# A change to a kernel

A Trainium2 kernel in raw Bass. Each change is traced through the code before it is run; then its result is given, and at the end why.

## The inputs

From the reference program:

~~~python
kernel_name = 'mk_flamingo_gated_d4_seqx_r8_73b3b2'
~~~

The reference program's inputs, by name, type and shape:

~~~text
x: float32 [8, 128, 512]
ctx_4096: float32 [8, 128, 512]
mask_Bx1x4096_ff1: float32 [8, 1, 512]
g_xattn: float32 [4]
g_ffn: float32 [4]
L0_xattn_Wq: float32 [64, 128]
L0_xattn_bq: float32 [64]
L0_xattn_Wk: float32 [64, 128]
L0_xattn_bk: float32 [64]
L0_xattn_Wv: float32 [64, 128]
L0_xattn_bv: float32 [64]
L0_xattn_Wo: float32 [128, 64]
L0_xattn_bo: float32 [128]
L0_ffn_w1: float32 [1376, 512]
L0_ffn_w2: float32 [1376, 512]
L0_ffn_w3: float32 [512, 1376]
L1_ffn_W_org: float32 [512, 512]
L1_ffn_lora_down: float32 [8, 512, 64]
L1_ffn_lora_up: float32 [8, 64, 512]
L1_ffn_lora_keys: float32 [8, 128]
L1_ffn_Wq: float32 [128, 512]
L2_xattn_Wq: float32 [1536, 512]
L2_xattn_Wk: float32 [384, 512]
L2_xattn_Wv: float32 [384, 512]
L2_xattn_Wo: float32 [512, 1536]
L2_ffn_W_base: float32 [512, 512]
L2_ffn_b_base: float32 [512]
L2_ffn_W_router: float32 [8, 512]
L2_ffn_A: float32 [8, 16, 512]
L2_ffn_B: float32 [8, 512, 16]
L3_xattn_wq: float32 [512, 512]
L3_xattn_wk: float32 [128, 512]
L3_xattn_wv: float32 [128, 512]
L3_xattn_wo: float32 [512, 512]
L3_xattn_ln_w: float32 [512]
L3_ffn_w_gate: float32 [1376, 512]
L3_ffn_w_up: float32 [1376, 512]
L3_ffn_w_down: float32 [512, 1376]
~~~

## The kernel

This version passes the check below. Parts that the changes do not touch are left out, as marked.

~~~python
from contextlib import ExitStack
import numpy as np
import concourse.bass as bass
from concourse import mybir
F32 = mybir.dt.float32
F16 = mybir.dt.float16
BF16 = mybir.dt.bfloat16
U32 = mybir.dt.uint32
ALU = mybir.AluOpType
ACT = mybir.ActivationFunctionType
AX = mybir.AxisListType
P = 128
NB = 8
D = 512
KT = D // P
EPS = 1e-5
def after(eng, sem, value):
    eng.wait_ge(sem, value)
    if not isinstance(value, int):
        eng.sem_inc(PASSED[str(eng.engine)], 1)
# ... lines 21 to 25 left out
        sb = self.sb
# ... lines 27 to 51 left out
    def sb(self, name, shape, dt=F32, ctx=None):
        return (ctx or self.ctx).enter_context(self.nc.sbuf_tensor(name, shape, dt))
    def sem(self, name, ctx=None):
        if ctx is None:
            return self.ctx.enter_context(self.nc.semaphore(name))
        self.stage_sems.append(self.nc.alloc_semaphore(name=name))
        return self.stage_sems[-1]
# ... lines 59 to 73 left out
def layernorm_all(chip, tag, transposed, loads=None, rms=False, prepare=None, scratch=None):
    nc = chip.nc
    sem, base = chip.ln_sems, dict(chip.ln_counts)
# ... lines 77 to 79 left out
    with ExitStack() as ctx:
        if transposed:
            hn = scratch if scratch is not None else chip.sb("ln_h" + tag, [P, 2, D], F32, ctx)
            ps = ctx.enter_context(nc.psum_tensor("ln_ps" + tag, [P, 2, D], F32))
# ... lines 84 to 86 left out
                def _(sp):
                    for dst, src, landed in loads:
                        sp.dma_start(dst, src).then_inc(landed, 16)
# ... lines 90 to 125 left out
            def _(pool):
                pool.wait_ge(sem["meanvar_ready"], base["meanvar_ready"] + NB + 1)
                nc.gpsimd.tensor_tensor(rstd[:], mv[:, :, 1], chip.ln_mhalf[:], ALU.pow)\
                  .then_inc(sem["rstd_ready"], 1)
                if rms:
                    pool.wait_ge(sem["meanvar_ready"], base["meanvar_ready"] + NB + 3)
                    nc.gpsimd.tensor_tensor(chip.ln_rms[:], mv[:, :, 1], chip.ln_mhalf[:], ALU.pow)\
                      .then_inc(sem["rstd_ready"], 1)
                if prepare:
                    prepare(pool)
# ... lines 136 to 154 left out
                def _(act):
                    with act.Fori(0, NB // 2) as pair:
                        for u in range(2):
                            b = pair * 2 + u
                            after(act, sem["transposed"], b + (base["transposed"] + 1))
                            nc.scalar.copy(h_t[:, :, bass.ds(b * P, P)],
                                           ps[:, u, :].rearrange("p (k t) -> p k t", k=KT))\
                              .then_inc(sem["stored"], 1)
# ... lines 163 to 171 left out
    def __init__(self, chip, sem, name="next"):
# ... lines 173 to 204 left out
def l0_attention(chip):
    nc, a = chip.nc, chip.args
    h_n = chip.hall[:, :].rearrange("p (b n) -> p b n", b=NB)
    with ExitStack() as ctx:
        sb = lambda n, s, d=F32: chip.sb("a0_" + n, s, d, ctx)
        sem = lambda n: chip.sem("a0_" + n, ctx)
        ps = lambda n, s, d=F32: ctx.enter_context(nc.psum_tensor("a0_" + n, s, d))
# ... lines 212 to 226 left out
        raw = sb("raw", [P, 2, D])
# ... lines 228 to 239 left out
        pproj, psa, pst = ps("proj", [P, D]), ps("sa", [P, 2, D]), ps("st", [P, 2, D])
# ... lines 241 to 282 left out
        spread = lambda b: 8 * 16 * (b // 2 + 1)
# ... lines 284 to 287 left out
        with nc.Block() as block:
# ... lines 289 to 374 left out
            def _(pe):
# ... lines 376 to 390 left out
                def scores(b, m):
# ... lines 392 to 410 left out
                def scores_t(b, m):
# ... lines 412 to 428 left out
                def weighted_values(b, e):
# ... lines 430 to 559 left out
            def _(dve):
# ... lines 561 to 582 left out
                def maxima(b, m):
                    t, q = m % 2, PAIRS0[m][0] % 4
                    dve.wait_ge(s_sa, b * 4 + m + 1)
                    to = nmax[:, :].rearrange("p (q x) -> p q x", q=4)[:, q:q + 3:2, 4 * t:4 * t + 4]
                    nc.vector.tensor_reduce(to, psa[:, :, :].rearrange("p e (n j) -> p e n j", n=WN),
                                            AX.X, ALU.max, negate=True).then_inc(s_max, 1)
# ... lines 589 to 663 left out
MT = (HF + P - 1) // P
MLAST = HF - (MT - 1) * P
# ... lines 666 to 682 left out
def l0_ffn(chip):
# ... lines 684 to 696 left out
    with ExitStack() as ctx:
        sb = lambda n, s, d=F32: chip.sb("f0_" + n, s, d, ctx)
        sem = lambda n: chip.sem("f0_" + n, ctx)
        ps = lambda n, s, d=F32: ctx.enter_context(nc.psum_tensor("f0_" + n, s, d))
# ... lines 701 to 747 left out
        rows = lambda m: MLAST if isinstance(m, int) and m == MT - 1 else P
        blocks = lambda t: t.rearrange("p (g e) -> p g e", e=64)
        per_block = lambda t, n: t.rearrange("p (g a) -> p g a", a=1).broadcast_to([P, n, 64])
        with nc.Block() as block:
# ... lines 752 to 771 left out
            def _(pool):
                pool.wait_ge(first_norm.s_mv, 2 * NB)
                nc.gpsimd.tensor_tensor(chip.ln_rstd[:], chip.ln_mv[:, :, 1], chip.ln_mhalf[:], ALU.pow)\
                  .then_inc(first_norm.s_rstd, NB)
                diagonals(pool)
                for b in range(NB):
                    norm.rstd(pool, b)
# ... lines 779 to 896 left out
                def step(m, u):
                    silu(m, 0)
                    w3_scaled(m + 1, 1 - u)
                    stored(m + 1, 1 - u, 0)
                    stored(m + 1, 1 - u, 1)
                    silu(m, 1)
# ... lines 903 to 925 left out
            def _(dve):
                dve.sem_inc(s_h, 2)
                def maxima(m, u, landed):
                    after(dve, s_wl[u], landed)
                    nc.vector.tensor_reduce(am[:, u, :], blocks(wch[:, u, :]), AX.X, ALU.max,
                                            apply_absolute_value=True).then_inc(s_am, 1)
# ... lines 932 to 1025 left out
def l2_attention_loads(chip):
    wq, wk, wv, wo = l2_attention_weights(chip)
# ... lines 1028 to 1045 left out
def l1_attention(chip):
# ... lines 1047 to 1049 left out
    with ExitStack() as ctx:
        sb = lambda n, s, d=F32: chip.sb("a1_" + n, s, d, ctx)
        sem = lambda n: chip.sem("a1_" + n, ctx)
        ps = lambda n, s, d=F32: ctx.enter_context(nc.psum_tensor("a1_" + n, s, d))
        ptr, pout = ps("ps_tr", [P, 2, D]), ps("ps_out", [P, 2, KT, D // 2])
        pkv, py = ps("ps_kv", [P, 4, P]), ps("ps_y", [P, D])
# ... lines 1056 to 1066 left out
        s_k = sem("head_columns_ready")
# ... lines 1068 to 1080 left out
        with nc.Block() as block:
            @block.sync
            def _(sp):
                for dst, src, landed in l2_attention_loads(chip):
                    sp.dma_start(dst, src).then_inc(landed, 16)
            @block.gpsimd
            def _(pool):
                nc.gpsimd.memset(same[:], 1.0).then_inc(s_c, 1)
                v = same[:, :].rearrange("p (g e) -> p g e", g=H1)
                pool.wait_ge(s_c, 1)
                nc.gpsimd.affine_select(out=v, in_=v, compare_op=ALU.is_ge, fill=0.0, base=0,
                                        pattern=[[-C1, H1], [0, C1]], channel_multiplier=1).then_inc(s_c, 1)
                pool.wait_ge(s_c, 2)
                nc.gpsimd.affine_select(out=v, in_=v, compare_op=ALU.is_ge, fill=0.0, base=C1 - 1,
                                        pattern=[[C1, H1], [0, C1]], channel_multiplier=-1).then_inc(s_c, 1)
# ... lines 1096 to 1158 left out
            def _(dve):
                dve.sem_inc(s_x, 1)
                def maxima(pair):
                    for u in range(2):
                        b = pair * 2 + u
                        nc.vector.tensor_reduce(nmx[:, bass.ds(b, 1)], chip.ctx_n[:, bass.ds(b, 1), :], AX.X, ALU.max,
                                                negate=True).then_inc(s_nmx, 1)
# ... lines 1166 to 1189 left out
                def updated(pair):
                    for u in range(2):
                        b = pair * 2 + u
                        after(dve, s_y, b + 1)
                        nc.vector.scalar_tensor_tensor(out=chip.x_at(b), in0=py[:, :], scalar=chip.tanh_g[:, 1:2],
                                                       in1=chip.x_at(b), op0=ALU.mult, op1=ALU.add).then_inc(s_x, 1)
                        row_stats(chip, dve, b, s_x, b + 2)
                def step(pair, further, more=True):
                    key_values(pair)
                    if further:
                        maxima(pair + 2)
                    if more:
                        keys_stored(pair + 1)
                    normalized(pair)
                    updated(pair)
# ... lines 1205 to 1207 left out
                for u in range(2):
                    nc.vector.tensor_copy(kv[:, u, P:KW], same[:, :].rearrange("p (g e) -> p g e", g=H1)[:, :, 0])\
                      .then_inc(s_k, 1)
                dve.wait_ge(s_k, 2)
# ... lines 1212 to 1217 left out
def l1_ffn(chip):
# ... lines 1219 to 1221 left out
    worg, down, up, wq, keys = l1_ffn_weights(chip)
    HALF = NB // 2
    with ExitStack() as ctx:
        sb = lambda n, s, d=F32: chip.sb("f1_" + n, s, d, ctx)
        sem = lambda n: chip.sem("f1_" + n, ctx)
        ps = lambda n, s, d=F32: ctx.enter_context(nc.psum_tensor("f1_" + n, s, d))
# ... lines 1228 to 1259 left out
        with nc.Block() as block:
            @block.gpsimd
            def _(pool):
                nc.gpsimd.memset(ones[:], 1.0).then_inc(s_c, 1)
                for b in range(NB):
                    norm.rstd(pool, b)
            @block.tensor
            def _(pe):
# ... lines 1268 to 1277 left out
                def queries():
                    pe.wait_ge(s_hm, 1)
                    for k in range(KT):
                        mm = nc.tensor.matmul(pq, wq[:, k, :], hm[:, k, :], start=(k == 0), stop=(k == KT - 1))
                    mm.then_inc(s_q, 1)
                def scores():
                    pe.wait_ge(s_qk, 1)
                    nc.tensor.matmul(pscore, ones[:], qk[:, :, :].rearrange("p b e -> p (b e)"), start=True, stop=True)\
                      .then_inc(s_sc, 1)
# ... lines 1287 to 1317 left out
            def _(act):
                act.wait_ge(s_sh, 1)
                nc.scalar.activation(e8[:, :, :], e8[:, :, :], ACT.Exp).then_inc(s_e, 1)
                for b in range(NB):
                    act.wait_ge(s_tn, b + 1)
                    nc.scalar.copy(h_t[:, :, b * P:(b + 1) * P], ptn[:, :].rearrange("p (k t) -> p k t", k=KT))\
                      .then_inc(s_hn, 1)
            @block.vector
            def _(dve):
# ... lines 1327 to 1336 left out
                nc.vector.tensor_reduce(mx[:, :], scored, AX.X, ALU.max).then_inc(s_mx, 1)
                dve.wait_ge(s_mx, 1)
                nc.vector.tensor_tensor(e8[:, :, :], scored, per_batch(mx, E1), ALU.subtract).then_inc(s_sh, 1)
                dve.wait_ge(s_e, 1)
                nc.vector.tensor_reduce(es[:, :], e8[:, :, :], AX.X, ALU.add).then_inc(s_es, 1)
# ... lines 1342 to 1357 left out
                def updated(b):
                    dve.wait_ge(s_y, b + 1)
                    nc.vector.scalar_tensor_tensor(out=chip.x_at(b), in0=pout[:, b % 2, :], scalar=chip.tanh_g[:, 5:6],
                                                   in1=chip.x_at(b), op0=ALU.mult, op1=ALU.add).then_inc(s_x, 1)
# ... lines 1362 to 1377 left out
WDC = 6 * P
WDO = HF - WDC
class MxRounder:
    def __init__(self, nc, width, buf, sem, in_place=False):
# ... lines 1382 to 1417 left out
    def shift(self, dve, count, src, r, c, t1=None, t2=None):
# ... lines 1419 to 1422 left out
        nc.vector.tensor_tensor(t1, src, ma, ALU.add).then_inc(self.s_t1, 1)
        after(dve, self.s_t1, count * 3 + 1)
        nc.vector.tensor_tensor(t2, t1, ma, ALU.subtract).then_inc(self.s_t1, 1)
# ... lines 1426 to 1443 left out
def l2_attention(chip):
    nc = chip.nc
    h_t = chip.hall[:, :].rearrange("p (k t) -> p k t", k=KT)
    wq, wk, wv, wo = l2_attention_weights(chip)
# ... lines 1448 to 1451 left out
    with ExitStack() as ctx:
        sb = lambda n, s, d=F32: chip.sb("a2_" + n, s, d, ctx)
        sem = lambda n: chip.sem("a2_" + n, ctx)
# ... lines 1455 to 1479 left out
        raw = [chip.regA[:, 15360 + WDC * i:15360 + WDC * i + WDC] for i in range(2)]
# ... lines 1481 to 1508 left out
        ps = lambda n, s, d=F32: ctx.enter_context(nc.psum_tensor("a2_ps_" + n, s, d))
        pst, pb, po, py = ps("st", [P, KV2, D]), ps("b", [P, 2, D]), ps("o", [P, D]), ps("y", [P, D])
# ... lines 1511 to 1513 left out
        with nc.Block() as block:
# ... lines 1515 to 1535 left out
            def _(pool):
                constants(pool)
            @block.tensor
            def _(pe):
                pe.wait_ge(chip.s_l2a, 16 * L2_LOADS)
                pe.wait_ge(s_c, 3)
                def queries(b, u, free=None):
                    if free:
                        after(pe, *free)
                    for g in range(G2):
                        for k in range(KT):
                            mm = nc.tensor.matmul(pb[:, u % 2, g * P:(g + 1) * P], wq_of(k, u, g),
                                                  h_t[:, k, bass.ds(b * P, P)], start=(k == 0), stop=(k == KT - 1))
                    mm.then_inc(s_qp, 1)
                def keys(b, u, free=None):
                    if free:
                        after(pe, *free)
                    for part, src in ((0, chip.ctx_t), (1, h_t)):
                        for k in range(KT):
                            mm = nc.tensor.matmul(pb[:, 1 - u % 2, part * P:(part + 1) * P], wk_of(k, u),
                                                  src[:, k, bass.ds(b * P, P)], start=(k == 0), stop=(k == KT - 1))
                    mm.then_inc(s_kp, 1)
# ... lines 1558 to 1565 left out
                def scores(b, pair, free=None):
# ... lines 1567 to 1585 left out
                def scores_t(b, part):
# ... lines 1587 to 1598 left out
                def weighted_values(b, first=False):
# ... lines 1600 to 1660 left out
            def _(act):
                def static_copies(b):
                    nc.scalar.copy(cs[:], chip.ctx_t[:, :, bass.ds(b * P, P)]).then_inc(s_cs, 1)
                    nc.scalar.copy(hs[:], h_t[:, :, bass.ds(b * P, P)]).then_inc(s_cs, 1)
                def queries(b, u):
                    after(act, s_qp, b * 3 + (u + 1))
                    nc.scalar.copy(qt[:, u, :], pb[:, u % 2, :]).then_inc(s_qt, 1)
                def keys(b, u):
                    after(act, s_kp, b * 3 + (u + 1))
                    nc.scalar.copy(kt[:, u, :], pb[:, 1 - u % 2, 0:2 * P]).then_inc(s_kt, 1)
# ... lines 1671 to 1696 left out
            def _(dve):
# ... lines 1698 to 1701 left out
                def updated(b):
                    after(dve, s_y, b + 1)
                    nc.vector.scalar_tensor_tensor(out=chip.x_at(b), in0=py[:, :], scalar=chip.tanh_g[:, 2:3],
                                                   in1=chip.x_at(b), op0=ALU.mult, op1=ALU.add).then_inc(s_x, 1)
# ... lines 1706 to 1716 left out
                def maxima(b, pair):
                    after(dve, s_sa, b * 2 + (pair + 1))
                    for half in range(2):
                        to = nmax[:, :].rearrange("p (r x) -> p r x", r=KV2)[:, 2 * half:2 * half + 2,
                                                                             2 * pair:2 * pair + 2]
                        nc.vector.tensor_reduce(to, pst[:, 2 * half:2 * half + 2, :]
                                                .rearrange("p r (e s) -> p r e s", e=2), AX.X, ALU.max, negate=True)\
                          .then_inc(s_max, 1)
# ... lines 1725 to 1733 left out
                def normalized(b, u):
# ... lines 1735 to 1737 left out
                    nc.vector.tensor_tensor(ot[:, u, :], pst[:, u, :], rec[:, :], ALU.mult).then_inc(s_ot, 1)
                def front(b, values0=True):
# ... lines 1740 to 1748 left out
                def rounding(j, p, parts):
                    r, c = (P, WDC) if p == 3 else (GU[p][1], D)
                    src, count = raw[p % 2][0:r, 0:c], j * 4 + p
# ... lines 1752 to 1801 left out
def l2_ffn(chip):
    nc = chip.nc
    h_t = chip.hall[:, :].rearrange("p (k t) -> p k t", k=KT)
    with ExitStack() as ctx:
        sb = lambda n, s, d=F32: chip.sb("f2_" + n, s, d, ctx)
        sem = lambda n: chip.sem("f2_" + n, ctx)
# ... lines 1808 to 1816 left out
        ps = lambda n, s, d=F32: ctx.enter_context(nc.psum_tensor("f2_ps_" + n, s, d))
# ... lines 1818 to 1820 left out
        half = sb("half", [P, 1])
# ... lines 1822 to 1845 left out
        with nc.Block() as block:
            @block.gpsimd
            def _(pool):
                nc.gpsimd.memset(half[:], 0.5).then_inc(s_c, 1)
                nc.gpsimd.iota(iota[:], pattern=[[1, E2]], base=0, channel_multiplier=0).then_inc(s_c, 1)
                with pool.Fori(0, NB // 2) as pair:
                    for u in range(2):
                        b = pair * 2 + u
                        after(pool, s_y, b + 1)
                        nc.gpsimd.tensor_copy(hs[:, u, :, :], h_t[:, :, bass.ds(b * P, P)]).then_inc(s_hs, 1)
                l3_queries_laid_out(chip, pool, raw_queries)
            @block.tensor
            def _(pe):
                pe.wait_ge(chip.s_l2f, 16 * 4)
                pe.wait_ge(s_c, 2)
                pe.sem_inc(s_y, 2)
# ... lines 1862 to 1879 left out
            def _(act):
                with act.Fori(0, NB // 2) as pair:
                    for u in range(2):
                        b = pair * 2 + u
                        after(act, s_nmx, b + 1)
                        nc.scalar.activation(e8[:, u, :], pr[:, u, 0:E2], ACT.Exp, bias=nmx[:, u, :]).then_inc(s_e, 1)
                    for u in range(2):
                        b = pair * 2 + u
                        after(act, s_tr, b + 1)
                        nc.scalar.copy(hwt[:, u, :], ptr[:, u, 0:P]).then_inc(s_hwt, 1)
            @block.vector
            def _(dve):
                dve.sem_inc(s_x, 2)
# ... lines 1893 to 1898 left out
                with dve.Fori(0, NB // 2) as pair:
# ... lines 1900 to 1904 left out
                    for u in range(2):
# ... lines 1906 to 1910 left out
                        nc.vector.scalar_tensor_tensor(out=ts[:, u, :], in0=top[:, u, 0:1], scalar=top[:, u, 1:2],
                                                       in1=half[:], op0=ALU.add, op1=ALU.mult).then_inc(s_ch, 1)
# ... lines 1913 to 1920 left out
                        nc.vector.scalar_tensor_tensor(out=c1[:, u, :], in0=c0[:, u, :], scalar=1.0, in1=c1[:, u, :],
                                                       op0=ALU.mult, op1=ALU.add).then_inc(s_ch, 1)
                        after(dve, s_ch, b * STEPS + 8)
                        nc.vector.scalar_tensor_tensor(out=hw[:, u, :].rearrange("p (e r) -> p e r", e=E2),
# ... lines 1925 to 1927 left out
                                                       .broadcast_to([P, E2, R2]),
                                                       op0=ALU.mult, op1=ALU.mult).then_inc(s_hw, 1)
                    for u in range(2):
                        b = pair * 2 + u
                        nc.vector.tensor_tensor(chip.x_at(b), chip.x_at(b), bias, ALU.add).then_inc(s_xb, 1)
                    for u in range(2):
# ... lines 1934 to 1936 left out
                        nc.vector.scalar_tensor_tensor(out=chip.x_at(b), in0=pout[:, u, :], scalar=chip.tanh_g[:, 6:7],
                                                       in1=chip.x_at(b), op0=ALU.mult, op1=ALU.add).then_inc(s_x, 1)
                        row_stats(chip, dve, b, s_x, b + 3)
# ... lines 1940 to 1946 stand in the diff
            r[:, o1:o2].rearrange("p (k o) -> p k o", k=KT),
            r[:, o2:o3].rearrange("p (k o) -> p k o", k=KT),
            r[:, o3:o3 + KT])
def l3_attention_loads(chip, raw_queries):
# ... lines 1951 to 1957 stand in the diff
           [(wo[HD3 * g:HD3 * g + HD3, :, :], own(g), landed) for g in range(KV3)]
L3_LOADS = 4 + KV3
def l3_queries_laid_out(chip, pool, raw):
    nc = chip.nc
# ... lines 1962 to 1972 stand in the diff
    reg = chip.regA[:, L3W:L3W + (n + MT * D) // 2].bitcast(BF16)
    return (reg[:, 0:n].rearrange("p (k h) -> p k h", k=KT),
            reg[:, n:n + MT * D].rearrange("p (m d) -> p m d", m=MT))
def l3_ffn_input(chip):
    step = chip.regB[:, 0:NB * 3 * D // 2].bitcast(BF16).rearrange("p (j c n) -> p j c n", j=NB, c=3)
    return step[:, :, 0, :]
class RoundedInput:
# ... lines 1980 to 1994 left out
    def meanvar(self, dve, b, count, x_updated):
# ... lines 1996 to 2001 left out
        nc.vector.tensor_tensor(chip.ln_mv[:, bass.ds(b, 1), :].rearrange("p a n -> p (a n)"), self.mv[:, :],
                                self.eps[:, :], ALU.add).then_inc(self.s_mv, 1)
# ... lines 2004 to 2009 left out
    def begun(self, dve, b, count, rstd_here=True):
# ... lines 2011 to 2013 left out
        chip.nc.vector.tensor_scalar(self.h[:, :], chip.x_at(b), chip.ln_mv[:, bass.ds(b, 1), 0],
                                     chip.ln_rstd[:, bass.ds(b, 1)], ALU.subtract, ALU.mult).then_inc(self.s_h, 1)
# ... lines 2016 to 2021 left out
        self.mx.clip(dve, count, self.of(b), P, D, self.s_xq, t2=self.of(b))
    def of(self, b):
        return self.out[:, bass.ds(b, 1), :].rearrange("p a n -> p (a n)")
def l3_attention(chip):
    nc = chip.nc
    h_t = chip.hall[:, :].rearrange("p (k t) -> p k t", k=KT)
    wq, wk, wo, wv, lnw = l3_attention_weights(chip)
    QG = HEADS3 // KV3
    RG = 4
    NC = KV3 // RG
    NQ = NC * QG
    ORDER = (0, 2, 4, 6, 1, 3, 5, 7)
    with ExitStack() as ctx:
        sb = lambda n, s, d=F32: chip.sb("a3_" + n, s, d, ctx)
        sem = lambda n: chip.sem("a3_" + n, ctx)
# ... lines 2037 to 2049 stand in the diff
        pt = sb("p_t", [P, KV3, D])
        rec = sb("rec", [P, D])
# ... lines 2052 to 2059 left out
        s_k = sem("masks_ready")
        s_cs = sem("ctx_b_ready")
        s_qp = sem("q_projected")
        s_kp = sem("k_projected")
        s_vp = sem("v_projected")
# ... lines 2065 to 2071 stand in the diff
        s_nt = sem("max_transposed")
        s_nmb = sem("neg_max_block_ready")
# ... lines 2074 to 2080 left out
        def constants(pool):
# ... lines 2082 to 2085 left out
            for half in range(2):
                nc.gpsimd.memset(ones32[:, half, 16 * half:16 * half + 16], 1.0).then_inc(s_c, 1)
        layernorm_all(chip, "a3", transposed=True, rms=True, prepare=constants, scratch=pt[:, 0:2, :])
        ps = lambda n, s, d=F32: ctx.enter_context(nc.psum_tensor("a3_ps_" + n, s, d))
# ... lines 2090 to 2159 stand in the diff
                                         start=False, stop=True, skip_group_check=True).then_inc(s_st, 1)
                def weighted_values(b, s, half):
                    if half == 0:
                        after(pe, s_o, b + 1)
                    after(pe, s_pt, b * KV3 + (4 * half + 4))
                    for out, of in ((po, lambda g: v32[:, s, 32 * g:32 * g + 32]), (pden, lambda g: ones32[:, half, :])):
                        for j in range(4):
                            g = 2 * j + half
                            mm = nc.tensor.matmul(out[32 * j:32 * j + 32, :], of(g), pt[:, g, :], start=(half == 0),
                                                  stop=(half == 1), skip_group_check=True)
                    if half == 1:
                        mm.then_inc(s_pv, 1)
                def output(b, heads, after_weights=True):
# ... lines 2173 to 2176 left out
                    for i in heads:
                        mm = nc.tensor.matmul(py[:, :], ot[:, i * P:(i + 1) * P], wo[:, i, :], start=(i == 0),
                                              stop=(i == QG - 1))
# ... lines 2180 to 2182 left out
                def weights_transposed(j, f, first=False):
# ... lines 2184 to 2196 left out
                    else:
                        for m in ((0, 1, 2, 3, 4, 5), (6, 7, 8, 9, 10))[f - 2]:
                            r = P if m < MT - 1 else MLAST
                            at = m * P - WDO * (f - 2)
                            to = (m - 6 * (f - 2)) * P
# ... lines 2202 to 2252 stand in the diff
                def context(b):
                    if not isinstance(b, int) or b:
                        after(act, s_vp, b)
# ... lines 2256 to 2266 stand in the diff
                    after(act, s_st, b * KV3 + (n + 1))
                    nc.scalar.activation(pt[:, ORDER[n], :], pst[:, n % 2, :], ACT.Exp, scale=float(HD3) ** -0.5)\
                      .then_inc(s_pt, 1)
                def weights_stored(j, f):
                    after(act, s_tr, j * 4 + (f + 1))
                    if f < 2:
                        width = (232, 112)[f]
                        nc.scalar.copy(wgu[:, :, bass.ds(j * STEP_ROWS + 232 * f, width)],
                                       pw[:, 0:KT * width].rearrange("p (k h) -> p k h", k=KT)).then_inc(s_ws, 1)
                    elif f == 2:
                        nc.scalar.copy(wd[:, 0:6, bass.ds(j * WDR, WDR)],
                                       pw[:, 0:6 * P].rearrange("p (m d) -> p m d", m=6)[:, :, 0:WDR]).then_inc(s_ws, 1)
                    else:
                        nc.scalar.copy(wd[:, 6:10, bass.ds(j * WDR, WDR)],
                                       pw[:, 0:4 * P].rearrange("p (m d) -> p m d", m=4)[:, :, WDR:2 * WDR])\
                          .then_inc(s_wm, 1)
# ... lines 2283 to 2301 stand in the diff
                    weights_stored(b, 3)
                    exponentials(b, 6)
# ... lines 2304 to 2320 stand in the diff
                  .then_inc(s_k, 1)
                for c in range(NC):
# ... lines 2323 to 2331 stand in the diff
                    after(dve, s_y, b + 1)
                    nc.vector.scalar_tensor_tensor(out=chip.x_at(b), in0=py[:, :], scalar=chip.tanh_g[:, 3:4],
                                                   in1=chip.x_at(b), op0=ALU.mult, op1=ALU.add).then_inc(s_x, 1)
# ... lines 2335 to 2345 stand in the diff
                                          pv_.rearrange("p (j a d) -> p j a d", j=4, a=2)).then_inc(s_v, 1)
                def maxima(b, unit):
                    c, pair = unit // 2, unit % 2
                    after(dve, s_sa, b * 4 + (unit + 1))
                    to = nmax[:, :].rearrange("p (r x) -> p r x", r=RG)[:, 2 * pair:2 * pair + 2, QG * c:QG * c + QG]
                    nc.vector.tensor_reduce(to, pa[:, :, :].rearrange("p e (i j) -> p e i j", i=QG), AX.X, ALU.max,
                                            negate=True).then_inc(s_max, 1)
                def maxima_spread(b):
                    after(dve, s_nt, b + 1)
                    nc.vector.tensor_tensor(nmb[:, :, :],
                                            pn.rearrange("p (a t) -> p a t", a=1).broadcast_to([P, QG, P]),
                                            head4[:, :].rearrange("p (i a) -> p i a", a=1).broadcast_to([P, QG, P]),
# ... lines 2358 to 2362 left out
                    nc.vector.tensor_tensor(ot[:, :], po[:, :], rec[:, :], ALU.mult).then_inc(s_o, 1)
                def step(b, s, before=True, rounds=True):
# ... lines 2365 to 2371 stand in the diff
                        maxima(n, unit)
                    maxima_spread(n)
                    if before:
                        updated(b - 1)
                    back(b)
# ... lines 2377 to 2393 stand in the diff
                back(NB - 1)
                rounded.ended(dve, NB - 3, NB - 3)
# ... lines 2396 to 2398 left out
def l3_ffn(chip):
# ... lines 2400 to 2402 left out
    with ExitStack() as ctx:
        sb = lambda n, s, d=F32: chip.sb("f3_" + n, s, d, ctx)
        sem = lambda n: chip.sem("f3_" + n, ctx)
        ps = lambda n, s, d=F32: ctx.enter_context(nc.psum_tensor("f3_ps_" + n, s, d))
# ... lines 2407 to 2427 left out
        with nc.Block() as block:
            @block.sync
            def _(sp):
                with sp.Fori(0, NB) as b:
                    after(sp, s_x, b + 1)
                    sp.dma_start(chip.out[bass.ds(b, 1)].rearrange("b p n -> p (b n)"), chip.x_at(b))\
                      .then_inc(chip.s_out, 16)
                sp.wait_ge(chip.s_out, 16 * NB)
            @block.tensor
            def _(pe):
# ... lines 2438 to 2473 left out
                def step(b):
                    x_transposed(b + 1)
                    gate_and_up(b + 1)
                    hidden_transposed(b)
                    down(b)
                pe.sem_inc(s_ht, 4)
# ... lines 2480 to 2488 left out
            def _(act):
                def x_stored(b):
                    after(act, s_xp, b + 1)
                    nc.scalar.copy(xt[:, :, :], ptr[:, 0:D].rearrange("p (k t) -> p k t", k=KT)).then_inc(s_xt, 1)
# ... lines 2493 to 2496 left out
                def hidden_stored(b):
                    after(act, s_hp, b * 2 + 1)
                    nc.scalar.copy(ht[:, 0:8, :], ptr[:, :].rearrange("p (m t) -> p m t", m=8)).then_inc(s_ht, 1)
# ... lines 2500 to 2502 left out
                    nc.scalar.copy(ht[0:MLAST, MT - 1, :], ptr[0:MLAST, (MT - 9) * P:(MT - 8) * P]).then_inc(s_ht, 1)
# ... lines 2504 to 2511 left out
            def _(dve):
# ... lines 2513 to 2518 left out
                def updated(b):
                    after(dve, s_y, b + 1)
                    nc.vector.scalar_tensor_tensor(out=chip.x_at(b), in0=pd[:, :], scalar=chip.tanh_g[:, 7:8],
                                                   in1=chip.x_at(b), op0=ALU.mult, op1=ALU.add).then_inc(s_x, 1)
# ... lines 2523 to 2577 left out
    a["l3_wk"] = k_tiles(np.repeat(i["L3_xattn_wk"].reshape(KV3, HD3, D), 4, axis=0).reshape(-1, D))
# ... lines 2579 to 2595 left out
~~~

## The check

Each version is built for the chip and then run in the instruction-level simulator with its race detector on. The run must end, and the outputs must be finite and agree with the reference within bounds. A version can fail by a data race, a semaphore race, a deadlock, NaN or inf, wrong values, a read of memory that it has not written, or a refusal by the build. The simulator fills memory that was never written with NaN and refuses most reads of bytes that still belong to an earlier tile.

## Change 1, to the kernel above

~~~diff
--- before.py
+++ after.py
@@ -1940,7 +1940,7 @@
 HEADS3, KV3, HD3 = 32, 8, 16
 def l3_attention_weights(chip):
     r = chip.regA
-    q, k, v = KT * HEADS3 * 2 * HD3, KT * KV3 * 2 * HD3, KT * KV3 * HD3
+    q, k, v = KT * HEADS3 * HD3, KT * KV3 * HD3, KT * KV3 * HD3
     o1, o2, o3 = q + k, q + k + KT * D, q + k + KT * D + v
     return (r[:, 0:q].rearrange("p (k o) -> p k o", k=KT),
             r[:, q:o1].rearrange("p (k o) -> p k o", k=KT),
@@ -1951,7 +1951,7 @@
     wq, wk, wo, wv, lnw = l3_attention_weights(chip)
     a, landed = chip.args, chip.s_l3a
     own = lambda g: a["l3_wo"][64 * (g % 2):64 * (g % 2) + 64, g // 2, :].rearrange("(i d) o -> d i o", d=HD3)
-    keys = a["l3_wk"].rearrange("p k (g c) -> p (k g) c", g=KV3)[:, :, 0:2 * HD3]
+    keys = a["l3_wk"].rearrange("p k (g c) -> p (k g) c", g=KV3)[:, :, 0:HD3]
     return [(raw_queries, a["l3_wq"], landed),
             (wk.rearrange("p k (g c) -> p (k g) c", g=KV3), keys, landed),
             (wv, a["l3_wv"], landed), (lnw, a["l3_lnw"], landed)] + \
@@ -1962,11 +1962,9 @@
     wq, lnw = l3_attention_weights(chip)[0], l3_attention_weights(chip)[4]
     pool.wait_ge(chip.s_l3a, 16 * L3_LOADS)
     for k in range(KT):
-        for c in range(2):
-            src = raw[:, k, 256 * c:256 * c + 256].rearrange("p (r i d) -> p i r d", r=4, i=4)
-            dst = wq[:, k, 512 * c:512 * c + 512].rearrange("p (i r h d) -> p i r h d", i=4, r=4, h=2)
-            for half in range(2):
-                nc.gpsimd.tensor_scalar(dst[:, :, :, half], src, lnw[:, k:k + 1], None, ALU.mult)
+        src = raw[:, k, :].rearrange("p (g i d) -> p i g d", g=KV3, i=HEADS3 // KV3)
+        dst = wq[:, k, :].rearrange("p (i g d) -> p i g d", g=KV3, i=HEADS3 // KV3)
+        nc.gpsimd.tensor_scalar(dst, src, lnw[:, k:k + 1], None, ALU.mult)
 L3W = 7696
 def l3_ffn_weights(chip):
     n = KT * BOTH
@@ -2037,13 +2035,13 @@
         sel2 = sb("sel2", [P, NC, P], BF16)
         sel2c = sb("sel2_column", [P, NC])
         head4 = sb("head4", [P, QG])
-        lowk = sb("low_k", [P, 2])
         ones32 = sb("ones32", [P, 2, 32])
         cs = sb("ctx_b", [P, KT, P])
-        qhi = sb("q_hi", [P, 2, NQ * P], F16)
-        qlo = sb("q_lo", [P, 2, NQ * P], F16)
-        khi = sb("k_hi", [P, NC * P], F16)
-        k4 = sb("k_split", [P, 2, NC * P], F16)
+        qhi = sb("q_hi", [P, 3, NQ * P], F16)
+        qlo = sb("q_lo", [P, 3, NQ * P], F16)
+        qsrc = sb("q_parts", [P, 2, 2, QG * P], F16)
+        ksrc = sb("k_parts", [P, 2, 2, P], F16)
+        k4 = sb("k_split", [P, 3, NC * P], F16)
         v32 = sb("v_pad", [P, 2, KV3 * 32])
         nmax = sb("neg_max", [P, P])
         nmb = sb("neg_max_block", [P, QG, P], BF16)
@@ -2065,7 +2063,9 @@
         s_qhi = sem("q_hi_ready")
         s_qlo = sem("q_lo_ready")
         s_khi = sem("k_hi_ready")
-        s_k4 = sem("k_split_ready")
+        s_klo = sem("k_lo_ready")
+        s_spk = [sem(f"q_hi_and_k_spread_{t}") for t in range(3)]
+        s_spl = [sem(f"q_lo_spread_{t}") for t in range(3)]
         s_v = sem("v_ready")
         s_sa = sem("scores_ready")
         s_max = sem("max_ready")
@@ -2090,70 +2090,92 @@
         pa, pst = ps("a", [P, 2, D]), ps("st", [P, 2, D])
         po, pden = ps("o", [P, D]), ps("den", [P, D])
         pm, py = ps("mix", [P, D]), ps("y", [P, D])
-        pk, pv_, pn = pm[:, 0:2 * P], pm[:, 2 * P:3 * P], pm[:, 3 * P:4 * P]
+        pk, pv_, pn = pm[:, 0:P], pm[:, 2 * P:3 * P], pm[:, 3 * P:4 * P]
         with nc.Block() as block:
+            @block.sync
+            def _(sp):
+                twice = lambda rows: rows.rearrange("p (a n) -> p a n", a=1).broadcast_to([64, 2, QG * P])
+                def spread(b):
+                    s, t = b % 2, b % 3
+                    sp.wait_ge(s_qhi, b + 1)
+                    for c in range(NC):
+                        sp.dma_start(qhi[:, t, c * QG * P:(c + 1) * QG * P], twice(qsrc[64 * c:64 * c + 64, s, 0, :]))\
+                          .then_inc(s_spk[t], 16)
+                    sp.wait_ge(s_klo, b + 1)
+                    for c in range(NC):
+                        sp.dma_start(k4[:, t, c * P:(c + 1) * P], ksrc[64 * c:64 * c + 64, s, :, :])\
+                          .then_inc(s_spk[t], 16)
+                    sp.wait_ge(s_qlo, b + 1)
+                    for c in range(NC):
+                        sp.dma_start(qlo[:, t, c * QG * P:(c + 1) * QG * P], twice(qsrc[64 * c:64 * c + 64, s, 1, :]))\
+                          .then_inc(s_spl[t], 16)
+                for b in range(NB):
+                    spread(b)
             @block.gpsimd
             def _(pool):
                 rounded.constants(pool)
-                with pool.Fori(0, NB) as b:
+                for b in range(NB):
                     rounded.rstd(pool, b, b)
             @block.tensor
             def _(pe):
                 pe.wait_ge(s_c, 5)
-                pe.wait_ge(s_k, 5)
+                pe.wait_ge(s_k, 4)
                 pe.sem_inc(s_pv, 1)
                 cb = lambda b: lambda k: chip.ctx_t[:, k, bass.ds(b * P, P)]
                 hb = lambda b: lambda k: h_t[:, k, bass.ds(b * P, P)]
                 def queries(b, tiles):
+                    if b == 1 and tiles[0] == 0:
+                        pe.wait_ge(s_qlo, 1)
                     for u in tiles:
                         for k in range(KT):
-                            mm = nc.tensor.matmul(pa[:, u // QG, (u % QG) * P:(u % QG + 1) * P],
-                                                  wq[:, k, u * P:(u + 1) * P], hb(b)(k),
+                            mm = nc.tensor.matmul(pa[:, 0, u * P:(u + 1) * P], wq[:, k, u * P:(u + 1) * P], hb(b)(k),
                                                   start=(k == 0), stop=(k == KT - 1))
-                    if tiles[-1] == NQ - 1:
+                    if tiles[-1] == QG - 1:
                         mm.then_inc(s_qp, 1)
                 def keys(b):
-                    for c in range(NC):
-                        for k in range(KT):
-                            mm = nc.tensor.matmul(pk[:, c * P:(c + 1) * P], wk[:, k, c * P:(c + 1) * P], cb(b)(k),
-                                                  start=(k == 0), stop=(k == KT - 1))
+                    if b:
+                        pe.wait_ge(s_klo, b)
+                    for k in range(KT):
+                        mm = nc.tensor.matmul(pk, wk[:, k, :], cb(b)(k), start=(k == 0), stop=(k == KT - 1))
                     mm.then_inc(s_kp, 1)
                 def values(b):
                     after(pe, s_cs, b + 1)
+                    pe.wait_ge(s_klo, min(b + 2, NB))
                     for k in range(KT):
                         mm = nc.tensor.matmul(pv_, cs[:, k, :], wv[:, k, :], start=(k == 0), stop=(k == KT - 1))
                     mm.then_inc(s_vp, 1)
-                def scores(b, s, unit):
+                def scores(b, unit):
                     c, pair = unit // 2, unit % 2
                     if unit == 0:
-                        after(pe, s_qlo, b + 1)
-                        after(pe, s_k4, b + 2)
+                        pe.wait_ge(s_qlo, min(b + 2, NB))
+                        pe.wait_ge(s_spk[b % 3], 64 * (b // 3 + 1))
                     else:
                         after(pe, s_max, b * 4 + unit)
                     for i in range(QG):
                         for e in range(2):
                             r = slice(32 * (2 * pair + e), 32 * (2 * pair + e) + 32)
                             mm = nc.tensor.matmul(pa[:, e, i * P:(i + 1) * P],
-                                                  qhi[r, s, (c * QG + i) * P:(c * QG + i + 1) * P],
-                                                  k4[r, s, c * P:(c + 1) * P], start=True, stop=True)
+                                                  qhi[r, b % 3, (c * QG + i) * P:(c * QG + i + 1) * P],
+                                                  k4[r, b % 3, c * P:(c + 1) * P], start=True, stop=True)
                     mm.then_inc(s_sa, 1)
                 def maxima_as_rows(b):
                     after(pe, s_v, b + 1)
                     after(pe, s_max, b * 4 + 4)
                     nc.tensor.transpose(pn, nmax[:], chip.ident[:]).then_inc(s_nt, 1)
-                def scores_t(b, s, pair):
+                def scores_t(b, pair):
                     units = []
                     for n in (2 * pair, 2 * pair + 1):
                         g = ORDER[n]
                         units.append((n, g // RG, slice(32 * (g % RG), 32 * (g % RG) + 32)))
                     if pair == 0:
                         after(pe, s_nmb, b + 1)
+                        pe.wait_ge(s_spl[b % 3], 32 * (b // 3 + 1))
                     else:
                         after(pe, s_pt, b * KV3 + 2 * pair)
                     for part in (qhi, qlo):
                         for n, c, r in units:
-                            nc.tensor.matmul(pst[:, n % 2, :], k4[r, s, c * P:(c + 1) * P],
-                                             part[r, s, c * QG * P:(c + 1) * QG * P], start=(part is qhi), stop=False,
+                            nc.tensor.matmul(pst[:, n % 2, :], k4[r, b % 3, c * P:(c + 1) * P],
+                                             part[r, b % 3, c * QG * P:(c + 1) * QG * P], start=(part is qhi), stop=False,
                                              skip_group_check=True)
                     for n, c, r in units:
                         nc.tensor.matmul(pst[:, n % 2, :], sel2[r, c, :], nmb[r, :, :].rearrange("p i t -> p (i t)"),
@@ -2202,51 +2224,50 @@
                             mm = nc.tensor.transpose(pw[0:r, to:to + P], rdown[:, bass.ds(j, 1), at:at + r]
                                                      .rearrange("p a n -> p (a n)"), chip.ident16[:])
                     mm.then_inc(s_tr, 1)
-                def step(b, s, before=True, last=False):
-                    n = b + 1
-                    scores_t(b, s, 0)
-                    if not last:
-                        queries(n, range(0, 4))
+                def step(b):
+                    n, further = b + 1, b + 2
+                    before, last = b > 0, b == NB - 1
+                    scores_t(b, 0)
+                    if further < NB:
+                        queries(further, range(0, 2))
                     weights_transposed(b, 0, first=not before)
-                    scores_t(b, s, 1)
-                    if not last:
-                        queries(n, range(4, 8))
+                    scores_t(b, 1)
+                    if further < NB:
+                        queries(further, range(2, 4))
                     weights_transposed(b, 1)
-                    if not last:
-                        keys(n)
+                    if further < NB:
+                        keys(further)
                     weights_transposed(b, 2)
-                    scores_t(b, s, 2)
+                    scores_t(b, 2)
                     weights_transposed(b, 3)
                     if not last:
-                        scores(n, 1 - s, 0)
+                        scores(n, 0)
                         values(n)
-                    weighted_values(b, s, 0)
+                    weighted_values(b, b % 2, 0)
                     if not last:
-                        scores(n, 1 - s, 1)
-                    scores_t(b, s, 3)
+                        scores(n, 1)
+                    scores_t(b, 3)
                     if not last:
-                        scores(n, 1 - s, 2)
+                        scores(n, 2)
                     if before:
                         output(b - 1, range(0, 2))
                     if not last:
-                        scores(n, 1 - s, 3)
+                        scores(n, 3)
                     if before:
                         output(b - 1, range(2, 4))
                     if not last:
                         maxima_as_rows(n)
-                    weighted_values(b, s, 1)
-                queries(0, range(0, 8))
+                    weighted_values(b, b % 2, 1)
+                queries(0, range(0, 4))
                 keys(0)
-                scores(0, 0, 0)
+                queries(1, range(0, 4))
+                keys(1)
                 values(0)
-                for unit in range(1, 4):
-                    scores(0, 0, unit)
+                for unit in range(4):
+                    scores(0, unit)
                 maxima_as_rows(0)
-                step(0, 0, before=False)
-                with pe.Fori(0, NB // 2 - 1) as pair:
-                    for u in range(2):
-                        step(pair * 2 + (u + 1), 1 - u)
-                step(NB - 1, 1, last=True)
+                for b in range(NB):
+                    step(b)
                 output(NB - 1, range(0, 4), after_weights=False)
             @block.scalar
             def _(act):
@@ -2256,11 +2277,13 @@
                     nc.scalar.copy(cs[:], chip.ctx_t[:, :, bass.ds(b * P, P)]).then_inc(s_cs, 1)
                 def queries(b, s):
                     after(act, s_qp, b + 1)
-                    nc.scalar.copy(qhi[:, s, :], pa[:, :, :].rearrange("p a n -> p (a n)")).then_inc(s_qhi, 1)
-                def keys(b):
+                    if b >= 2:
+                        act.wait_ge(s_spk[(b - 2) % 3], 64 * ((b - 2) // 3 + 1))
+                        act.wait_ge(s_spl[(b - 2) % 3], 32 * ((b - 2) // 3 + 1))
+                    nc.scalar.copy(qsrc[:, s, 0, :], pa[:, 0, :]).then_inc(s_qhi, 1)
+                def keys(b, s):
                     after(act, s_kp, b + 1)
-                    after(act, s_k4, b + 1)
-                    nc.scalar.copy(khi[:], pk).then_inc(s_khi, 1)
+                    nc.scalar.copy(ksrc[:, s, 0, :], pk).then_inc(s_khi, 1)
                 def exponentials(b, n):
                     if n == 0:
                         after(act, s_pv, b + 1)
@@ -2283,19 +2306,20 @@
                         nc.scalar.copy(wd[0:MLAST, 10:11, bass.ds(j * WDR, WDR)],
                                        pw[0:MLAST, 4 * P:5 * P].rearrange("p (m d) -> p m d", m=1)[:, :, WDR:2 * WDR])\
                           .then_inc(s_ws, 1)
-                def step(b, s, last=False):
-                    if not last:
+                def step(b):
+                    further = b + 2
+                    if b + 1 < NB:
                         context(b + 1)
                     exponentials(b, 0)
                     exponentials(b, 1)
                     weights_stored(b, 0)
                     exponentials(b, 2)
                     exponentials(b, 3)
-                    if not last:
-                        queries(b + 1, 1 - s)
+                    if further < NB:
+                        queries(further, further % 2)
                     weights_stored(b, 1)
-                    if not last:
-                        keys(b + 1)
+                    if further < NB:
+                        keys(further, further % 2)
                     weights_stored(b, 2)
                     exponentials(b, 4)
                     exponentials(b, 5)
@@ -2304,17 +2328,14 @@
                     exponentials(b, 7)
                 pw = py[:, :].bitcast(BF16)
                 context(0)
-                queries(0, 0)
-                keys(0)
-                step(0, 0)
-                with act.Fori(0, NB // 2 - 1) as pair:
-                    for u in range(2):
-                        step(pair * 2 + (u + 1), 1 - u)
-                step(NB - 1, 1, last=True)
+                for b in range(2):
+                    queries(b, b)
+                    keys(b, b)
+                for b in range(NB):
+                    step(b)
             @block.vector
             def _(dve):
                 dve.sem_inc(s_o, 1)
-                dve.sem_inc(s_k4, 1)
                 dve.sem_inc(s_x, 1)
                 id_ = chip.ident[:, :]
                 nc.vector.tensor_reduce(head4[:], id_.rearrange("p (b i) -> p i b", i=QG), AX.X, ALU.add)\
@@ -2323,9 +2344,7 @@
                     nc.vector.tensor_reduce(sel2c[:, c:c + 1],
                                             id_.rearrange("p (r c i) -> p c r i", r=RG, c=8)[:, c], AX.XY, ALU.add)\
                       .then_inc(s_k, 1)
-                nc.vector.tensor_reduce(lowk[:, 0:1], id_.rearrange("p (r h y) -> p h r y", r=RG, h=2)[:, 1], AX.XY,
-                                        ALU.add, negate=True).then_inc(s_k, 1)
-                dve.wait_ge(s_k, 4)
+                dve.wait_ge(s_k, 3)
                 nc.vector.tensor_copy(sel2[:, :, :], sel2c[:, :].rearrange("p (c a) -> p c a", a=1)
                                       .broadcast_to([P, NC, P])).then_inc(s_k, 1)
                 def updated(b):
@@ -2335,11 +2354,10 @@
                     rounded.meanvar(dve, b, b, (s_x, b + 2))
                 def front(b, s):
                     after(dve, s_qhi, b + 1)
-                    nc.vector.tensor_tensor(qlo[:, s, :], pa[:, :, :].rearrange("p a n -> p (a n)"), qhi[:, s, :],
-                                            ALU.subtract).then_inc(s_qlo, 1)
+                    nc.vector.tensor_tensor(qsrc[:, s, 1, :], pa[:, 0, :], qsrc[:, s, 0, :], ALU.subtract)\
+                      .then_inc(s_qlo, 1)
                     after(dve, s_khi, b + 1)
-                    nc.vector.scalar_tensor_tensor(out=k4[:, s, :], in0=khi[:], scalar=lowk[:, 0:1], in1=pk,
-                                                   op0=ALU.mult, op1=ALU.add).then_inc(s_k4, 1)
+                    nc.vector.tensor_tensor(ksrc[:, s, 1, :], pk, ksrc[:, s, 0, :], ALU.subtract).then_inc(s_klo, 1)
                 def values(b, s):
                     after(dve, s_vp, b + 1)
                     nc.vector.tensor_copy(v32[:, s, :].rearrange("p (j a d) -> p j a d", j=4, a=4)[:, :, 0:4:3, :],
@@ -2365,7 +2383,8 @@
                     n = b + 1
                     if rounds:
                         rounded.begun(dve, b - 2, b - 2)
-                    front(n, 1 - s)
+                    if b + 2 < NB:
+                        front(b + 2, s)
                     maxima(n, 0)
                     values(n, 1 - s)
                     for unit in range(1, 4):
@@ -2377,17 +2396,16 @@
                     if rounds:
                         rounded.ended(dve, b - 2, b - 2)
                 dve.wait_ge(rounded.s_eps, 2)
-                front(0, 0)
-                maxima(0, 0)
+                for b in range(2):
+                    front(b, b)
                 values(0, 0)
-                for unit in range(1, 4):
+                for unit in range(4):
                     maxima(0, unit)
                 maxima_spread(0)
                 step(0, 0, before=False, rounds=False)
                 step(1, 1, rounds=False)
-                with dve.Fori(1, NB // 2 - 1) as pair:
-                    for u in range(2):
-                        step(pair * 2 + u, u)
+                for b in range(2, NB - 2):
+                    step(b, b % 2)
                 step(NB - 2, 0)
                 rounded.begun(dve, NB - 3, NB - 3)
                 updated(NB - 2)
~~~

### Trace

1. The diff, in order.
- `l3_attention_weights`: q shrinks to 2048 columns and k to 512; the offsets in `regA` move.
- `l3_attention_loads`: 16 columns per group instead of 32.
- `l3_queries_laid_out`: order (i g d), no doubling.
- Buffers: `lowk` and `khi` go; `qhi`, `qlo` and `k4` get three slots; `qsrc` and `ksrc` are new, with two slots.
- Semaphores: `s_k4` goes; `s_klo`, `s_spk[3]` and `s_spl[3]` are added.
- SP: a new block of spreading DMAs. Pool: unrolled.
- PE: queries and keys run two batches ahead, queries only into `pa` bank 0, `pk` one tile wide.
- ACT and DVE: they follow, unrolled; `s_k` targets change.

2. Weights. q = 4·32·16 = 2048, o1 = 2560, o2 = 4608, o3 = 5120, end 5124; before, the end was 7684, and `L3W` is 7696. The new area lies inside the old one. Head g·4+i is read from `raw` as (g i d), which equals the old 256c+64r+16i+d with g = 4c+r. `l3_wk` repeats each group of 16 four times, so 0:16 is one copy. The DMAs of `wk` and `wo` now land from 2048 on, where before only Pool wrote below 4096. Could l2_ffn weights still live there? Pool wrote that range after waiting for `s_y` ≥ 8, with 2 pre-added by PE, so batches 6 and 7 could still be running. Live weights there would already have raced. The lines that issue the loads are left out; no fault is visible.

3. Spread layout. Query tile u gives partition 16g+d. For c = 0, source rows 0..63 with a doubled middle dimension fill destination partitions 2·row+a, so group g takes 32g..32g+31, with copies at 2d and 2d+1. `ksrc` [64, 2, 128] puts hi at 2d and lo at 2d+1. The product over 32 rows is q·(khi+klo), as before. Does any later dimension step partitions? The Trainium skill's DMA page warns that such SBUF patterns mis-address. Here the source's later dimensions step 0 or 128 elements within a row, and the destination's partitions are its dim 0. Element counts agree: 64·2·512 = 128·512 and 64·2·128 = 128·128. The ranks differ; no printed rule refuses that.

4. DMA counts. Batch b adds 2·16 for `qhi` and 2·16 for `k4` to `s_spk[b%3]`, 64 in all, and 32 to `s_spl[b%3]`. PE waits for 64·(b//3+1) and 32·(b//3+1): b = 0 gives 64 and 32, b = 4 gives 128 and 64, b = 7 gives 192 and 96. These are full totals. Can batch 3 help to meet the wait for batch 0? Its DMAs need `s_qhi` ≥ 4. Before that, ACT has waited for `s_spk[0]` ≥ 64 and `s_spl[0]` ≥ 32 in `queries(2)`, and PE has passed both waits for batch 0. No mixed increments.

5. Reuse of `qsrc` and `ksrc`. Batch 2 overwrites slot 0. ACT first waits for both spreads of batch 0, which cover hi and lo of q and both halves of k. DVE's read of `qsrc[:, 0, 0, :]` precedes `s_qlo`, which precedes the `qlo` DMA. DVE's writes of the lo halves follow `s_qhi` and `s_khi`, hence ACT's waits. At b = 7, slot 1, the wait is on batch 5: `s_spk[2]` ≥ 128 and `s_spl[2]` ≥ 64. Closed.

6. Reuse of `qhi`, `qlo` and `k4`. Batch 3 writes slot 0, last read by `scores_t(0, 3)` in PE step 0. Its DMAs follow `s_qhi` 4, hence `s_qp` 4, set by `queries(3, range(2, 4))` in step 1. The TensorE page states that matmuls complete in program order, so the reads of step 0 are over. Batch 7 against batch 4 is the same: its queries stand in step 5.

7. `pa` bank 0. In the prologue `queries(1)` waits for `s_qlo` 1, after both ACT and DVE have read batch 0. `scores(0, 0)` waits for `s_qlo` ≥ 2. In step b, could `queries(b+2)` overwrite scores that DVE still reads? `maxima_as_rows(b)`, earlier on PE, waited for `s_max` ≥ 4b+4. Then `scores(b+1, 0)` waits for `s_qlo` ≥ min(b+3, 8): step 0 gives 3, step 3 gives 6, steps 5 and 6 give 8. DVE starts its subtraction after `s_qhi`, so ACT's read is over.

8. The `pm` bank holds `pk`, `pv_` and `pn`, so order must hold for the bank. `keys(1)` waits for `s_klo` 1, and `values(0)` for 2. In step b, `keys(b+2)` follows `scores_t(b, 0)`, which waited for `s_nmb` ≥ b+1, so DVE has finished `pn`; `maxima_as_rows(b)` had waited for `s_v`. `values(b+1)` waits for `s_klo` ≥ min(b+3, 8), so both reads of `pk` are over. The transpose waits for `s_v` ≥ b+2. Readers alternate through `s_khi`. No overlap remains.

9. Progress. PE in the prologue needs ACT and DVE for batches 0 and 1, and they do those first; SP spreads batch 0 from `s_qhi`, `s_klo` and `s_qlo` 1. In step 0 DVE's `front(2, 0)` waits for `s_qhi` 3. ACT reaches that after exponentials 0 to 3, for which PE issues `scores_t(0, 0)` and `scores_t(0, 1)`, which need `s_nmb` 1, already given. ACT's extra spread waits concern batch 0, issued long before. PE at `scores(1, 0)` then needs only `front(2)` and the spread of batch 1. Step 3 repeats this with 5. In steps 6 and 7 there are no fronts, and the `min` caps match 8. `context(1)` needs `s_vp` 1, from the prologue. No cycle.

10. DVE bounds. The old Fori covered steps 2..5, and `range(2, NB - 2)` covers the same. `front(b+2, s)` has parity b%2 = s: step 5 does `front(7, 1)`, and `step(6, 0)` skips. `s_k` gets 1+2 = 3, the wait is for 3, then `sel2` makes 4, and PE waits for 4.

11. Other single buffers. Without `front` in step 6, is `v32` slot 1 free? `values(7, 1)` waits for `s_vp` 8, issued in PE step 6 after `weighted_values(5, …)`. `nmb` is rewritten after `s_nt`, behind `scores_t(b, 3)`. Both hold.

12. Legality. The subtractions take one PSUM and one SBUF input and write fp16 to SBUF. No new DMA touches PSUM. Pool's 4-D `tensor_scalar` is SBUF only. Space: before, 4096+4096+512+1024+8 = 9736 bytes; after, 6144+6144+4096+1024+1536 = 18944. The growth is 9208 bytes per partition; the total cannot be formed because region sizes are left out. Six semaphores more, net.

13. Weighing. No printed line gives a race, a cycle or a wrong value. The riskiest new access is the batch b+3 DMA into the slot of batch b, closed by `s_qhi` behind `s_qp` and by PE order. What stays open is the build: 9 KiB more SBUF and DMAs whose two sides differ in rank; after that, the unseen timing of the loads into `regA`. The forecast is a pass.

Verdict before the run: it passes the check (chance of passing: 80 in 100).

### Result

The version passed the check. It also gave the right result on a Trainium2 chip.

## Why change 1 passed

A near version failed with a data race:

~~~text
PsumBankConflict: PSUM bank conflict (core 0): Activation READ(a3_ps_mix) and the earlier PE WRITE(a3_ps_mix) both use PSUM bank 6, partitions 0-31, and nothing orders them: the earlier instruction is PE instruction #4512 and engine Activation is only synchronized with PE instructions through #4508.
Prior Instruction I-7752 :  PE Matmult out=[dt.float32@a3_ps_mix_set+256:[[512, 128], [1, 128]]] in=[dt.float32@weights_a_set+4992:[[16896, 128], [1, 128]], dt.float32@a3_ctx_b_set+384:[[512, 128], [1, 128]]] start_tensor_calc=False stop_tensor_calc=True tile_size=(128, 128) tile_position=(0, 0)  update:S[a3_v_projected]++1
[cut]
~~~

From that version to this one:

~~~diff
--- before.py
+++ after.py
@@ -2141,4 +2141,5 @@
                 def values(b):
                     after(pe, s_cs, b + 1)
+                    pe.wait_ge(s_klo, min(b + 2, NB))
                     for k in range(KT):
                         mm = nc.tensor.matmul(pv_, cs[:, k, :], wv[:, k, :], start=(k == 0), stop=(k == KT - 1))
~~~

`pk` and `pv_` are slices of one PSUM tile, `pm`. `keys` now runs ahead, so `values(b)` can start while the projection of batch b+1 is still being read by ACT's `nc.scalar.copy(ksrc[:, s, 0, :], pk)` and by DVE's subtraction. Different columns do not help: the Trainium skill's PSUM page says two engines must be kept apart per bank and 32-partition quadrant.

The deciding line is `pe.wait_ge(s_klo, min(b + 2, NB))`. DVE raises `s_klo` only after `s_khi`, so the count b+2 means ACT and DVE have both finished with batch b+1.

The near version lacks only this line. Its message pairs an Activation READ of `a3_ps_mix` with PE #4512, which writes from offset 256, reads `a3_ctx_b` and raises `a3_v_projected`: the last matmul of `values`. ACT is synchronized only through #4508, four matmuls earlier. That fits the last matmul of `keys`, and likely the prologue, where `keys(1)` directly precedes `values(0)`.

The kernel before the change needed no such line: `values(n)` followed `scores(n, ..., 0)`, whose `after(pe, s_k4, b + 2)` covered both reads of `pk`. The new `scores` waits for `s_qlo`, which DVE raises before it has read the newest `pk`.

The trace in hindsight. The forecast was right. Step 8 decided it: it treats `pk`, `pv_` and `pn` as one bank, and finds `values(0)` waiting for `s_klo` 2 and `values(b+1)` for min(b+3, 8), which closes exactly the pair in the near version's message. Step 13 ranks the reuse of the three spread slots as riskiest, while the near failure lay in the place of step 8. The pass settles the build doubts of steps 3 and 12, DMA sides of differing rank and 9208 more bytes. It also shows no fault from the `regA` loads of step 2, whose timing rests on left-out lines; the right result on the chip agrees.

To carry over. When a projection is moved ahead of its consumer and shares a PSUM bank with other slices, check that every later write to that bank waits for all engines still reading the moved slice, including waits formerly inherited from a matmul stage in between.
